# A change to a kernel

A Trainium2 kernel in raw Bass. Each change is traced through the code before it is run; then its result is given, and at the end why.

## The inputs

From the reference program:

~~~python
kernel_name = 'mk_flamingo_gated_d1_seqx_r4_c4e83a'
~~~

The reference program's inputs, by name, type and shape:

~~~text
x: float32 [8, 512, 256]
ctx_1024: float32 [8, 512, 256]
g_xattn: float32 [1]
g_ffn: float32 [1]
L0_xattn_Wq: float32 [256, 256]
L0_xattn_Wk: float32 [256, 256]
L0_xattn_Wv: float32 [256, 256]
L0_xattn_Wo: float32 [256, 256]
L0_ffn_Wg: float32 [256, 8]
L0_ffn_bg: float32 [8]
L0_ffn_W1: float32 [8, 256, 256]
L0_ffn_b1: float32 [8, 256]
L0_ffn_W2: float32 [8, 256, 256]
L0_ffn_b2: float32 [8, 256]
~~~

## The kernel

This version passes the check below. Parts that the changes do not touch are left out, as marked.

~~~python
from contextlib import ExitStack
import concourse.bass as bass
from concourse import mybir
ALU = mybir.AluOpType
ACT = mybir.ActivationFunctionType
AX = mybir.AxisListType
F32 = mybir.dt.float32
BF16 = mybir.dt.bfloat16
I32 = mybir.dt.int32
U32 = mybir.dt.uint32
P = 128
D = 256
KC = D // P
H = 16
EPS = 1e-5
GB = 4
# ... lines 17 to 22 stand in the diff
C_TOK = C_TRI8 + 64
C_NUM = C_TOK + 32
C_BLK = C_NUM + E * 32
C_END = C_BLK + 4
def wait(eng, sem, value):
    if isinstance(value, int) and value <= 0:
        return
    eng.wait_ge(sem, value)
# ... lines 31 to 35 left out
class Steps:
    def __init__(self, eng, sem, call, per_call):
        self.eng, self.sem, self.base, self.per, self.at = eng, sem, call * per_call, per_call, 0
    def then(self, ins, passed=None):
        ins.then_inc(self.sem, 1)
        self.at += 1
        assert self.at <= self.per
        if passed is None:
# ... lines 44 to 50 stand in the diff
    region = P + tokens
    blocks = tiles + E - 1
    x_v = x.rearrange("(p j) d -> p j d", p=P)
    rows = nc.dram_tensor("routed_rows", (E * region, ROW), F32).ap()
    with ExitStack() as stack:
        def sb(name, shape, dt=F32):
            return stack.enter_context(nc.sbuf_tensor("sb_" + name, shape, dt))
        def ps(name, shape):
            return stack.enter_context(nc.psum_tensor("ps_" + name, shape, F32))
# ... lines 60 to 68 stand in the diff
        b2_sb = sb("b2", [P, E, D])
        gates = sb("gates", [P, 2])
        tg = sb("tg", [P, 2])
        tri = sb("tri", [P, P], BF16)
        ones = sb("ones", [P, P], BF16)
        neg_half = sb("neg_half", [P, 2])
        x_sb = sb("x", [P, tiles, D])
        ct = sb("ct", [P, KC, 2, P])
        st = sb("st", [P, 2, 6])
# ... lines 78 to 85 stand in the diff
        qt = sb("qt", [P, 32, H])
        kt = sb("kt", [P, 32, H])
        vt = sb("vt", [P, 32, H])
# ... lines 89 to 95 left out
        at = sb("at", [P, 2, GB, 4, H])
        om = sb("om", [P, 2, H, 32])
        cn = sb("cn", [P, 2, H, H])
        ot = sb("ot", [P, KC, 2, P])
# ... lines 100 to 106 stand in the diff
        lw = sb("lw", [P, 2])
        oh = sb("oh", [P, 2, E])
        oh_b = sb("oh_b", [P, 2, E], BF16)
        base = sb("base", [P, E])
        rb = sb("rb", [P, 2, E])
        tot = sb("tot", [P, 2, E])
# ... lines 113 to 126 left out
        lap_d = sb("lap_d", [P, 2, 32], BF16)
        skip = sb("skip", [P, 64])
# ... lines 129 to 134 left out
        xbt = [sb(f"xbt_{i}", [P, KC, P]) for i in range(2)]
        ht = [sb(f"ht_{i}", [P, KC, P]) for i in range(2)]
        yo = [sb(f"yo_{i}", [P, D]) for i in range(2)]
# ... lines 138 to 154 stand in the diff
        qt_out, kt_out, vt_out = sem("qt_out"), sem("kt_out"), sem("vt_out")
        kb_done, vb_done = sem("kb_done"), sem("vb_done")
        score_done = sem("score_done")
        max_done, sub_done, exp_done = sem("max_done"), sem("sub_done"), sem("exp_done")
        at_done, at_out = sem("at_done"), sem("at_out")
        sum_done, inv_done, rt_done = sem("sum_done"), sem("inv_done"), sem("rt_done")
        av_done = sem("av_done")
# ... lines 162 to 168 stand in the diff
        pad_in = sem("pad_in")
        tab_step, tab_done = sem("tab_step"), sem("tab_done")
# ... lines 171 to 177 left out
        ident = cst[:, C_ID:C_ID + P]
        block = stack.enter_context(nc.Block())
        def slots(eng, pre, slot):
            pre()
            slot(0)
            slot(1)
            with eng.Fori(2, pairs - 1) as k:
                slot(k)
            slot(pairs - 1)
            slot(pairs)
            slot(pairs + 1)
        def has(k, shift):
            return not isinstance(k, int) or 0 <= k + shift < pairs
# ... lines 191 to 198 left out
        def fetch_w1(eng, b, q):
            ex = eng.value_load(tab[0:1, 1, bass.ds(b, 1)], min_val=0, max_val=E - 1)
            wait(eng, gelu_done, b - RING + 1)
# ... lines 202 to 219 stand in the diff
            def load(n):
                if has(n, 1):
                    load_x(n + 1)
# ... lines 223 to 229 stand in the diff
            sp.wait_ge(consts_ok, 1)
            sp.dma_start(rows.rearrange("(e r) w -> r e w", e=E)[0:P],
                         pad_row[:].unsqueeze(1).broadcast_to([P, E, ROW])).then_inc(pad_in, 16)
            sp.dma_start(w2_sb[:], w2).then_inc(late_in, 16)
            sp.dma_start(b2_sb[:].rearrange("p e d -> p (e d)"), b2.partition_broadcast(P)).then_inc(late_in, 16)
# ... lines 235 to 237 left out
            sp.wait_ge(tab_done, 1)
            sp.wait_ge(routed, 32 * pairs)
            sp.wait_ge(pad_in, 16)
            def fetch(b, q, turn):
                row = sp.value_load(tab[0:1, 0, bass.ds(b, 1)], min_val=0, max_val=(E - 1) * region + tokens)
                wait(sp, yf_done, b - RING + 1)
                sp.dma_start(xb[q][:], rows[bass.ds(row, P), :]).then_inc(xb_in[q], 16)
                if not isinstance(b, int) or b >= RING:
                    fetch_w1(sp, b, q)
            block_slots(sp, fetch, 0)
            for i in range(2):
# ... lines 249 to 281 stand in the diff
                                        y[:, T8 * g:T8 * (g + 1), :].rearrange("p t h -> p (t h)"), ident)
# ... lines 283 to 289 stand in the diff
                wait(pe, vt_out, n)
                wait(pe, ot_out, n - 1)
                transpose_y(y_v, 1, vt_done)
            def transpose_q(n):
                pe.wait_ge(yq_out, n + 1)
                pe.wait_ge(kt_out, n + 1)
                wait(pe, at_out, 2 * n - 1)
                transpose_y(y_q, 0, qt_done)
# ... lines 298 to 310 stand in the diff
            def transpose_a(n, more):
                for s in range(2):
# ... lines 313 to 317 left out
                    for g in range(GB):
                        last = pe.transpose(tr[s][:, g * P:(g + 1) * P],
                                            pe_x[:, s, g * P:(g + 1) * P], ident)
# ... lines 321 to 339 stand in the diff
                        last = pe.transpose(tr[1][:, q:q + P],
                                            cn[:, s, 8 * kc:8 * kc + 8, :].rearrange("p h i -> p (h i)"), ident)
                last.then_inc(ot_done, 1)
            def project_o(n, more):
# ... lines 344 to 389 stand in the diff
                    project_q(k + 1)
                    transpose_v(k + 1)
                if has(k, -1):
                    project_o(k - 1, more)
                if has(k, 0):
# ... lines 395 to 427 stand in the diff
                wait(pe, xbt_out, b - 1)
                for kc in range(KC):
                    last = pe.transpose(tr[i][:, kc * P:(kc + 1) * P], xbn[i][:, kc * P:(kc + 1) * P], ident)
                last.then_inc(xbt_done, 1)
            def layer1(b, q, turn):
                i = q % 2
                pe.wait_ge(xbt_out, b + 1)
                pe.wait_ge(w1_in[q], 16 * (turn + 1))
# ... lines 436 to 442 stand in the diff
            def layer2(b, i):
                ex = pe.value_load(tab[0:1, 1, bass.ds(b, 1)], min_val=0, max_val=E - 1)
# ... lines 445 to 458 stand in the diff
            def expert_slot(b, q, turn):
                i = q % 2
                known = isinstance(b, int)
# ... lines 462 to 466 left out
                    transpose_b(b + 2, i)
# ... lines 468 to 477 stand in the diff
                act.copy(qt[:].rearrange("p a b -> p (a b)"), tr[0][:]).then_inc(qt_out, 1)
            def copy_kt(n):
                act.wait_ge(kt_done, n + 1)
                wait(act, kb_done, 2 * n)
                act.copy(kt[:].rearrange("p a b -> p (a b)"), tr[0][:]).then_inc(kt_out, 1)
            def copy_vt(n):
                act.wait_ge(vt_done, n + 1)
                wait(act, vb_done, n)
                act.copy(vt[:].rearrange("p a b -> p (a b)"), tr[1][:]).then_inc(vt_out, 1)
# ... lines 487 to 490 left out
            def spread_k(n, first, end):
                if first == T_DVE:
                    wait(act, score_done, 2 * n)
                    act.wait_ge(kt_out, n + 1)
                last = spread(kb, kt, first, end)
                if end == T8:
                    last.then_inc(kb_done, 1)
            def spread_v(n):
                wait(act, av_done, 2 * n)
                act.wait_ge(vt_out, n + 1)
                spread(vb, vt, 0, T8).then_inc(vb_done, 1)
            def exps(n, s):
                act.wait_ge(sub_done, 2 * n + s + 1)
                act.activation(pe_x[:, s, :], pe_x[:, s, :], ACT.Exp, scale=float(H) ** -0.5).then_inc(exp_done, 1)
            def copy_at(n, s):
                act.wait_ge(at_done, 2 * n + s + 1)
                wait(act, av_done, 2 * n)
                act.copy(at[:, s].rearrange("p g c i -> p (g c) i"),
                         tr[s][:].rearrange("p (q w) -> p q w", w=32)[:, :, 0:H]).then_inc(at_out, 1)
            def copy_ot(n):
# ... lines 511 to 527 stand in the diff
                if has(k, 0):
# ... lines 529 to 537 stand in the diff
                if more:
# ... lines 539 to 553 stand in the diff
                i = q % 2
                known = isinstance(b, int)
                if not known or b < blocks:
# ... lines 557 to 563 stand in the diff
                    copy_xbt(b + 2, i)
                if known and b + 3 < RING:
                    fetch_w1(act, b + 3, b + 3)
            def copy_xbt(b, i):
                act.wait_ge(xbt_done, b + 1)
                wait(act, h_done, b - 1)
                act.copy(xbt[i][:].rearrange("p a b -> p (a b)"), tr[i][:, 0:KC * P]).then_inc(xbt_out, 1)
# ... lines 571 to 577 left out
        def _(dve):
# ... lines 579 to 584 stand in the diff
                for s in range(2):
# ... lines 586 to 608 stand in the diff
                for t in range(T_DVE):
                    last = dve.tensor_scalar(kb[:, :, t, :], kt[:], cst[:, C_MASK + t:C_MASK + t + 1], None, ALU.mult)
# ... lines 611 to 617 stand in the diff
                dve.tensor_tensor(pe_x[:, s, :].rearrange("p (t j) -> p t j", j=H), sv,
                                  mx[:, s, :].unsqueeze(2).broadcast_to([P, 32, H]), ALU.subtract).then_inc(sub_done, 1)
            def sums(n, s):
                dve.wait_ge(exp_done, 2 * n + s + 1)
                dve.tensor_reduce(sm[:, s, :], pe_x[:, s, :].rearrange("p (t j) -> p t j", j=H), AX.X, ALU.add).then_inc(sum_done, 1)
            def invert(n):
                dve.wait_ge(sum_done, 2 * n + 2)
                dve.reciprocal(rs[:], sm[:]).then_inc(inv_done, 1)
# ... lines 626 to 643 stand in the diff
                for s in range(2):
                    last = dve.bn_aggr(xs[:, s, D:D + 2], st1[:, s, :])
                step.then(last)
                dve.tensor_scalar(ve1[:], xs[:, :, D + 1], EPS, None, ALU.add).then_inc(res_var, 1)
                dve.tensor_copy(xs[:, :, D + 2], cst[:, bass.ds(C_TOK + 2 * n, 2)])
            def wide(ap):
                return ap.unsqueeze(1).broadcast_to([P, 2, E])
            def deep(ap):
# ... lines 652 to 661 stand in the diff
                for s in range(2):
                    last = dve.scalar_tensor_tensor(le[:, s, :], lg[:, s, :], lm[:, s:s + 1], cst[:, C_REV:C_REV + E],
                                                    ALU.is_equal, ALU.mult)
                step.then(last)
                step.then(dve.tensor_reduce(lw[:], le[:], AX.X, ALU.max))
                wait(dve, rank_done, n)
                dve.tensor_tensor(oh[:], le[:], deep(lw[:]), ALU.is_equal)
# ... lines 669 to 676 stand in the diff
                dve.wait_ge(rank_read, n + 1)
                dve.tensor_tensor(rb[:, 1, :], rb[:, 1, :], tot[:, 0, :], ALU.add)
                step.then(dve.tensor_tensor(base[:], base[:], tot[:, 0, :], ALU.add))
                dve.tensor_tensor(rb[:], rb[:], oh[:], ALU.mult)
                step.then(dve.tensor_tensor(base[:], base[:], tot[:, 1, :], ALU.add))
                step.then(dve.tensor_reduce(pos[:], rb[:], AX.X, ALU.add))
# ... lines 683 to 688 stand in the diff
                    read_ranks(k - 2)
# ... lines 690 to 719 stand in the diff
                dve.memset(ones[:], 1.0)
                dve.memset(mean_w[:], 1.0 / D)
# ... lines 722 to 755 stand in the diff
            step.then(dve.tensor_reduce(nb[:], nbm[:], AX.X, ALU.add))
            dve.scalar_tensor_tensor(org[:], nb[:], float(P), cst[:, C_BASE:C_BASE + E], ALU.mult, ALU.add)
# ... lines 758 to 761 left out
            def block_number(half, times_p):
                at_c = C_BLK + 2 * half + times_p
                return cst[:, at_c:at_c + 1]
# ... lines 765 to 785 left out
            step.then(dve.tensor_reduce(lap[:], past[:], AX.X, ALU.add))
            for half in range(2):
# ... lines 788 to 794 stand in the diff
                wait(dve, xbt_done, b - 1)
                dve.tensor_scalar(xbn[i][:], xb[q][:, 0:D], xb[q][:, D:D + 1], xb[q][:, D + 1:D + 2],
                                  ALU.subtract, ALU.mult).then_inc(xbn_done, 1)
            def finish(b, q, nth):
                i = q % 2
# ... lines 800 to 806 stand in the diff
                dve.scalar_tensor_tensor(yf[i][:], yo[i][:], tg[:, 1:2], xb[q][:, 0:D], ALU.mult, ALU.add).then_inc(yf_done, 1)
# ... lines 808 to 817 left out
        @block.gpsimd
# ... lines 819 to 824 stand in the diff
                pool.tensor_tensor(xs[:, :, D + 1], ve1[:], neg_half[:], ALU.pow).then_inc(res_pow, 1)
            def divide(n):
                pool.wait_ge(rt_done, n + 1)
                pool.wait_ge(om_done, 2 * n + 2)
# ... lines 829 to 833 left out
            def route(n):
                pool.wait_ge(pos_done, n + 1)
                wait_apart(pool, res_pow, n + 1, passed_pool)
                for s in range(2):
                    pool.indirect_dma_start(rows, bass.IndirectOffsetOnAxis(ap=pos_i[:, s:s + 1], axis=0),
                                            xs[:, s, :], None).then_inc(routed, 16)
# ... lines 840 to 860 stand in the diff
                pool.indirect_dma_start(out, bass.IndirectOffsetOnAxis(ap=tok_i[i][:, 0:1], axis=0),
                                        yf[i][:], None, bounds_check=tokens - 1, oob_is_err=False).then_inc(stored[i], 16)
            block_slots(pool, store, 0)
def kernel(x, ctx_1024, g_xattn, g_ffn, L0_xattn_Wq, L0_xattn_Wk, L0_xattn_Wv, L0_xattn_Wo, L0_ffn_Wg,
# ... lines 865 to 872 left out
    tokens = shape[0] * shape[1]
    tiles = tokens // P
    pairs = tiles // 2
    region = P + tokens
# ... lines 877 to 883 stand in the diff
    w2 = chunked(a["L0_ffn_W2"]).transpose(1, 0, 2, 3)
    p = np.arange(P)
    consts = np.zeros((P, C_END), np.float32)
# ... lines 887 to 891 left out
    consts[:, C_TRI8:C_TRI8 + E * E] = (np.arange(E)[None, :] <= np.arange(E)[:, None]).reshape(-1)
    consts[:, C_TOK:C_TOK + tiles] = tiles * p[:, None] + np.arange(tiles)[None, :]
# ... lines 894 to 901 stand in the diff
    nc = bacc.Bacc("TRN2", target_bir_lowering=False, num_devices=1)
# ... lines 903 to 907 left out
~~~

## The check

Each version is built for the chip and then run in the instruction-level simulator with its race detector on. The run must end, and the outputs must be finite and agree with the reference within bounds. A version can fail by a data race, a semaphore race, a deadlock, NaN or inf, wrong values, a read of memory that it has not written, or a refusal by the build. The simulator fills memory that was never written with NaN and refuses most reads of bytes that still belong to an earlier tile.

## Change 1, to the kernel above

~~~diff
--- before.py
+++ after.py
@@ -17,6 +17,7 @@
 T8 = 8
 T_DVE = 2
 E = 8
+DE = D + E
 RING = 8
 ROW = D + 4
 C_ID, C_TRI, C_MASK, C_REV, C_BASE, C_TRI8 = 0, P, 2 * P, 2 * P + 8, 2 * P + 16, 2 * P + 24
@@ -44,7 +45,7 @@
             self.eng.wait_ge(self.sem, self.base + self.at)
         else:
             wait_apart(self.eng, self.sem, self.base + self.at, passed)
-def flamingo_block(nc, x, ctx_t, g_x, g_f, w_qkvo, wg, bg, w1b, w2, b2, consts, out):
+def flamingo_block(nc, x, x_t, ctx_t, g_x, g_f, w_kv, w_qg, w_o, wo_t, bg, w1b, w2, b2, consts, out):
     tokens = x.shape[0]
     tiles = tokens // P
     pairs = tiles // 2
@@ -60,9 +61,11 @@
         def sem(name):
             return stack.enter_context(nc.semaphore(name))
         cst = sb("cst", [P, C_END])
-        wt = sb("wt", [P, 4, KC, D])
-        wg_sb = sb("wg", [P, KC, E])
-        wg_c = sb("wg_c", [P, KC, E])
+        wkv = sb("wkv", [P, 2, KC, D])
+        wqg = sb("wqg", [P, KC, DE])
+        wqg_c = sb("wqg_c", [P, KC, DE])
+        wo_sb = sb("wo", [P, KC, D])
+        wog = sb("wog", [P, KC, DE])
         mean_w = sb("mean_w", [P, P])
         bg_sb = sb("bg", [P, E])
         w2_sb = sb("w2", [P, E, KC, D])
@@ -78,8 +81,9 @@
         mv = sb("mv", [P, 2, 2])
         ve = sb("ve", [P, 2])
         rstd = sb("rstd", [P, 2])
-        xn = sb("xn", [P, 2, D])
         xt = sb("xt", [P, KC, 2, P])
+        q_n = sb("q_n", [P, 2, D])
+        xg = sb("xg", [P, pairs, 2, E])
         y_q = sb("y_q", [P, 32, H])
         y_k = sb("y_k", [P, 32, H])
         y_v = sb("y_v", [P, 32, H])
@@ -100,7 +104,6 @@
         xs = sb("xs", [P, 2, ROW])
         st1 = sb("st1", [P, 2, 6])
         ve1 = sb("ve1", [P, 2])
-        x1t = sb("x1t", [P, KC, 2, P])
         lg = sb("lg", [P, 2, E])
         lm = sb("lm", [P, 2])
         le = sb("le", [P, 2, E])
@@ -138,17 +141,18 @@
         yf = [sb(f"yf_{i}", [P, D]) for i in range(2)]
         tok_i = [sb(f"tok_i_{i}", [P, 1], U32) for i in range(2)]
         tr = [ps(f"tr{i}", [P, 512]) for i in range(2)]
-        pr = [ps(f"pr{i}", [P, 512]) for i in range(2)]
-        s_ps = ps("s", [P, 1024])
-        o_ps = ps("o", [P, 1024])
+        pr = ps("pr", [P, 1024])
+        so = ps("so", [P, 1024])
+        qg = ps("qg", [P, 1024])
+        rank_ps = qg[:, DE:DE + 4 * E]
         cst_in, gate_in, late_in = sem("cst_in"), sem("gate_in"), sem("late_in")
-        wq_in, wk_in, wv_in, wo_in = sem("wq_in"), sem("wk_in"), sem("wv_in"), sem("wo_in")
-        x_in, ct_in = sem("x_in"), sem("ct_in")
+        wk_in, wv_in, wq_in, wo_in = sem("wk_in"), sem("wv_in"), sem("wq_in"), sem("wo_in")
+        x_in, xt_in, ct_in = sem("x_in"), sem("xt_in"), sem("ct_in")
         setup_step, consts_ok, zero_ok = sem("setup_step"), sem("consts_ok"), sem("zero_ok")
-        tanh_ok, wg_mean, wg_ok = sem("tanh_ok"), sem("wg_mean"), sem("wg_ok")
+        tanh_ok, mean_done, wqg_ok = sem("tanh_ok"), sem("mean_done"), sem("wqg_ok")
+        wog_done, wog_ok = sem("wog_done"), sem("wog_ok")
         passed_dve, passed_pool = sem("passed_dve"), sem("passed_pool")
-        ln_step, ln_var, ln_pow, ln_done = sem("ln_step"), sem("ln_var"), sem("ln_pow"), sem("ln_done")
-        xt_done, xt_out = sem("xt_done"), sem("xt_out")
+        ln_step, ln_var, ln_pow, qn_done = sem("ln_step"), sem("ln_var"), sem("ln_pow"), sem("qn_done")
         q_done, k_done, v_done = sem("q_done"), sem("k_done"), sem("v_done")
         yq_out, yk_out, yv_out = sem("yq_out"), sem("yk_out"), sem("yv_out")
         qt_done, kt_done, vt_done = sem("qt_done"), sem("kt_done"), sem("vt_done")
@@ -162,7 +166,6 @@
         om_done = sem("om_done")
         cn_done, ot_done, ot_out, wo_done = sem("cn_done"), sem("ot_done"), sem("ot_out"), sem("wo_done")
         res_step, res_var, res_pow = sem("res_step"), sem("res_var"), sem("res_pow")
-        x1t_done, x1t_out, lg_done = sem("x1t_done"), sem("x1t_out"), sem("lg_done")
         pick_step, oh_done, rank_done = sem("pick_step"), sem("oh_done"), sem("rank_done")
         pos_step, rank_read, pos_done = sem("pos_step"), sem("rank_read"), sem("pos_done")
         routed = sem("routed")
@@ -202,18 +205,6 @@
             eng.dma_start(w1_sb[q][:], w1b[bass.ds(ex, 1)].rearrange("a p f -> p (a f)")).then_inc(w1_in[q], 16)
         @block.sync
         def _(sp):
-            def pre():
-                sp.dma_start(ct[:].rearrange("p a b c -> p (a b c)"), ctx_t[0]).then_inc(ct_in, 16)
-                sp.dma_start(wt[:, 1], w_qkvo[:, 1]).then_inc(wk_in, 16)
-                sp.dma_start(x_sb[:, 0:2, :], x_v[:, 0:2, :]).then_inc(x_in, 16)
-                sp.dma_start(wt[:, 2], w_qkvo[:, 2]).then_inc(wv_in, 16)
-                sp.dma_start(cst[:], consts).then_inc(cst_in, 16)
-                sp.dma_start(wt[:, 0], w_qkvo[:, 0]).then_inc(wq_in, 16)
-                sp.dma_start(gates[:, 0:1], g_x.partition_broadcast(P)).then_inc(gate_in, 16)
-                sp.dma_start(gates[:, 1:2], g_f.partition_broadcast(P)).then_inc(gate_in, 16)
-                sp.dma_start(wg_sb[:], wg).then_inc(gate_in, 16)
-                sp.dma_start(bg_sb[:], bg.partition_broadcast(P)).then_inc(gate_in, 16)
-                sp.dma_start(wt[:, 3], w_qkvo[:, 3]).then_inc(wo_in, 16)
             def load_x(n):
                 sp.wait_ge(x_in, 16 * n)
                 sp.dma_start(x_sb[:, bass.ds(2 * n, 2), :], x_v[:, bass.ds(2 * n, 2), :]).then_inc(x_in, 16)
@@ -223,7 +214,21 @@
                 sp.wait_ge(v_done, n)
                 sp.dma_start(ct[:].rearrange("p a b c -> p (a b c)"),
                              ctx_t[bass.ds(n, 1)].rearrange("a p f -> p (a f)")).then_inc(ct_in, 16)
-            pre()
+                sp.wait_ge(q_done, n)
+                sp.dma_start(xt[:].rearrange("p a b c -> p (a b c)"),
+                             x_t[bass.ds(n, 1)].rearrange("a p f -> p (a f)")).then_inc(xt_in, 16)
+            sp.dma_start(ct[:].rearrange("p a b c -> p (a b c)"), ctx_t[0]).then_inc(ct_in, 16)
+            sp.dma_start(wkv[:, 0], w_kv[:, 0]).then_inc(wk_in, 16)
+            sp.dma_start(wkv[:, 1], w_kv[:, 1]).then_inc(wv_in, 16)
+            sp.dma_start(wqg[:], w_qg).then_inc(wq_in, 16)
+            sp.dma_start(cst[:], consts).then_inc(cst_in, 16)
+            sp.dma_start(x_sb[:, 0:2, :], x_v[:, 0:2, :]).then_inc(x_in, 16)
+            sp.dma_start(xt[:].rearrange("p a b c -> p (a b c)"), x_t[0]).then_inc(xt_in, 16)
+            sp.dma_start(gates[:, 0:1], g_x.partition_broadcast(P)).then_inc(gate_in, 16)
+            sp.dma_start(gates[:, 1:2], g_f.partition_broadcast(P)).then_inc(gate_in, 16)
+            sp.dma_start(bg_sb[:], bg.partition_broadcast(P)).then_inc(gate_in, 16)
+            sp.dma_start(wo_sb[:], w_o).then_inc(wo_in, 16)
+            sp.dma_start(wog[:, :, 0:D], wo_t).then_inc(wo_in, 16)
             load_x(1)
             load(1)
             load(2)
@@ -249,33 +254,31 @@
                 sp.wait_ge(stored[i], 16 * ((blocks + 1 - i) // 2))
         @block.tensor
         def _(pe):
-            def transpose_x(n):
-                pe.wait_ge(ln_done, n + 1)
-                wait(pe, qt_out, n)
-                for kc in range(KC):
-                    for s in range(2):
-                        q = (kc * 2 + s) * P
-                        last = pe.transpose(tr[0][:, q:q + P], xn[:, s, kc * P:(kc + 1) * P], ident)
-                last.then_inc(xt_done, 1)
-            def project(src, w, bank, done):
+            def project(src, w, dst, width, done):
                 for s in range(2):
                     for kc in range(KC):
-                        last = pe.matmul(pr[bank][:, s * D:(s + 1) * D], lhsT=src[:, kc, s, :],
-                                         rhs=wt[:, w, kc, :], start=(kc == 0), stop=(kc == KC - 1))
+                        last = pe.matmul(dst[:, s * 512:s * 512 + width] if width > D else dst[:, s * D:(s + 1) * D],
+                                         lhsT=src[:, kc, s, :], rhs=w[:, kc, :],
+                                         start=(kc == 0), stop=(kc == KC - 1))
                 last.then_inc(done, 1)
+            def pr_read(n, out_sem):
+                if isinstance(n, int) and n < 3:
+                    wait(pe, out_sem, n)
+                else:
+                    pe.wait_ge(res_step, 3 * (n - 3) + 1)
             def project_k(n):
                 pe.wait_ge(ct_in, 16 * (n + 1))
+                pr_read(n, yk_out)
+                project(ct, wkv[:, 0], pr[:, 512:1024], D, k_done)
+            def project_v(n):
+                pr_read(n, yv_out)
+                project(ct, wkv[:, 1], pr[:, 0:512], D, v_done)
+            def project_q(n):
+                pe.wait_ge(xt_in, 16 * (n + 1))
+                wait(pe, qn_done, n)
                 wait(pe, yq_out, n)
-                wait(pe, oh_done, n - 2)
-                project(ct, 1, 1, k_done)
-            def project_v(n):
-                wait(pe, yv_out, n)
                 wait(pe, rank_read, n - 2)
-                project(ct, 2, 0, v_done)
-            def project_q(n):
-                pe.wait_ge(xt_out, n + 1)
-                pe.wait_ge(yk_out, n + 1)
-                project(xt, 0, 1, q_done)
+                project(xt, wqg_c, qg, DE, q_done)
             def transpose_y(y, bank, done):
                 for g in range(GB):
                     last = pe.transpose(tr[bank][:, g * P:(g + 1) * P],
@@ -283,7 +286,7 @@
                 last.then_inc(done, 1)
             def transpose_k(n):
                 pe.wait_ge(yk_out, n + 1)
-                pe.wait_ge(xt_out, n + 1)
+                wait(pe, qt_out, n)
                 transpose_y(y_k, 0, kt_done)
             def transpose_v(n):
                 pe.wait_ge(yv_out, n + 1)
@@ -298,13 +301,15 @@
             def scores(n):
                 pe.wait_ge(qt_out, n + 1)
                 pe.wait_ge(kb_done, 2 * n + 2)
-                wait(pe, sub_done, 2 * n)
+                if isinstance(n, int) and n == 0:
+                    pe.wait_ge(zero_ok, 1)
+                wait(pe, om_done, 2 * n)
                 for s in range(2):
                     for g in range(GB):
                         for c in range(4):
                             i = (g * 4 + c) * 2 + s
                             q = s * 512 + g * P
-                            last = pe.matmul(s_ps[32 * c:32 * c + H, q:q + P], lhsT=qt[:, i, :],
+                            last = pe.matmul(so[32 * c:32 * c + H, q:q + P], lhsT=qt[:, i, :],
                                              rhs=kb[:, i, :, :].rearrange("p t j -> p (t j)"),
                                              start=True, stop=True)
                     last.then_inc(score_done, 1)
@@ -321,19 +326,17 @@
                     last.then_inc(at_done, 1)
             def values(n, s):
                 pe.wait_ge(vb_done, n + 1)
-                wait(pe, om_done, 2 * n)
                 pe.wait_ge(at_out, 2 * n + s + 1)
                 for g in range(GB):
                     for c in range(4):
                         i = (g * 4 + c) * 2 + s
                         q = s * 512 + g * P
-                        last = pe.matmul(o_ps[32 * c:32 * c + H, q:q + P], lhsT=at[:, s, g, c, :],
+                        last = pe.matmul(so[32 * c:32 * c + H, q:q + P], lhsT=at[:, s, g, c, :],
                                          rhs=vb[:, i, :, :].rearrange("p t h -> p (t h)"),
                                          start=True, stop=True)
                 last.then_inc(av_done, 1)
             def transpose_o(n):
                 pe.wait_ge(cn_done, n + 1)
-                wait(pe, x1t_out, n)
                 for kc in range(KC):
                     for s in range(2):
                         q = (kc * 2 + s) * P
@@ -344,46 +347,27 @@
                 pe.wait_ge(ot_out, n + 1)
                 if more:
                     pe.wait_ge(yv_out, n + 3)
-                wait(pe, rank_read, n)
-                project(ot, 3, 0, wo_done)
-            def transpose_x1(n, halves):
-                pe.wait_ge(res_step, 3 * n + 1)
-                pe.wait_ge(at_out, halves)
-                for kc in range(KC):
-                    for s in range(2):
-                        q = (kc * 2 + s) * P
-                        last = pe.transpose(tr[1][:, q:q + P], xs[:, s, kc * P:(kc + 1) * P], ident)
-                last.then_inc(x1t_done, 1)
-            def logits(n, more):
-                pe.wait_ge(x1t_out, n + 1)
-                if more:
-                    pe.wait_ge(yq_out, n + 3)
-                wait(pe, oh_done, n)
-                for s in range(2):
-                    for kc in range(KC):
-                        last = pe.matmul(pr[1][:, s * E:(s + 1) * E], lhsT=x1t[:, kc, s, :],
-                                         rhs=wg_c[:, kc, :], start=(kc == 0), stop=(kc == KC - 1))
-                last.then_inc(lg_done, 1)
+                    pe.wait_ge(yk_out, n + 3)
+                project(ot, wog, pr, DE, wo_done)
             def ranks(n):
                 pe.wait_ge(oh_done, n + 1)
                 rhs = oh_b[:].rearrange("p s e -> p (s e)")
-                pe.matmul(pr[0][:, 0:2 * E], lhsT=tri[:], rhs=rhs, start=True, stop=True)
-                pe.matmul(pr[0][:, 2 * E:4 * E], lhsT=ones[:], rhs=rhs, start=True, stop=True).then_inc(rank_done, 1)
+                pe.matmul(rank_ps[:, 0:2 * E], lhsT=tri[:], rhs=rhs, start=True, stop=True)
+                pe.matmul(rank_ps[:, 2 * E:4 * E], lhsT=ones[:], rhs=rhs, start=True, stop=True).then_inc(rank_done, 1)
             def slot(k):
                 more = has(k, 1)
-                first = isinstance(k, int) and k == 0
                 if isinstance(k, int) and k == 1:
                     pe.wait_ge(consts_ok, 1)
-                    pe.wait_ge(wo_in, 16)
+                if more:
+                    project_k(k + 1)
                 if has(k, 0):
                     scores(k)
                 if has(k, -2):
                     ranks(k - 2)
-                if more:
-                    transpose_x(k + 1)
-                    project_k(k + 1)
                 if has(k, -1):
                     transpose_o(k - 1)
+                if isinstance(k, int) and k == 0:
+                    pe.wait_ge(wog_ok, 1)
                 if more:
                     project_v(k + 1)
                     transpose_k(k + 1)
@@ -395,33 +379,31 @@
                     transpose_a(k, more)
                 if more:
                     transpose_q(k + 1)
-                if first:
-                    pe.wait_ge(wg_ok, 1)
                 if has(k, 0):
                     values(k, 0)
-                if has(k, -1):
-                    transpose_x1(k - 1, 2 * k + 2 if has(k, 0) else 2 * pairs)
-                if has(k, 0):
                     values(k, 1)
-                if has(k, -1):
-                    logits(k - 1, more)
             def pre():
                 pe.wait_ge(wk_in, 16)
                 project_k(0)
+                pe.wait_ge(wq_in, 16)
+                pe.wait_ge(zero_ok, 1)
+                for kc in range(KC):
+                    last = pe.matmul(qg[:, 0:DE], lhsT=mean_w[:], rhs=wqg[:, kc, :], start=(kc == 0), stop=(kc == KC - 1))
+                last.then_inc(mean_done, 1)
                 pe.wait_ge(wv_in, 16)
                 project_v(0)
                 pe.wait_ge(cst_in, 16)
-                transpose_x(0)
                 transpose_k(0)
-                pe.wait_ge(wq_in, 16)
+                pe.wait_ge(wqg_ok, 1)
                 project_q(0)
                 transpose_v(0)
+                pe.wait_ge(wo_in, 32)
+                for hc in range(KC):
+                    for kc in range(KC):
+                        last = pe.matmul(pr[:, hc * E:(hc + 1) * E], lhsT=wo_sb[:, kc, hc * P:(hc + 1) * P],
+                                         rhs=wqg_c[:, kc, D:DE], start=(kc == 0), stop=(kc == KC - 1))
+                last.then_inc(wog_done, 1)
                 transpose_q(0)
-                pe.wait_ge(gate_in, 64)
-                pe.wait_ge(zero_ok, 1)
-                for kc in range(KC):
-                    last = pe.matmul(o_ps[:, 0:E], lhsT=mean_w[:], rhs=wg_sb[:, kc, :], start=(kc == 0), stop=(kc == KC - 1))
-                last.then_inc(wg_mean, 1)
             slots(pe, pre, slot)
             def transpose_b(b, i):
                 pe.wait_ge(xbn_done, b + 1)
@@ -436,7 +418,7 @@
                 wait(pe, gelu_done, b - 1)
                 for ic in range(KC):
                     for kc in range(KC):
-                        last = pe.matmul(pr[i][:, ic * P:(ic + 1) * P],
+                        last = pe.matmul(pr[:, 512 * i + ic * P:512 * i + (ic + 1) * P],
                                          lhsT=w1_sb[q][:, kc * D + ic * P:kc * D + (ic + 1) * P],
                                          rhs=xbt[i][:, kc, :], start=(kc == 0), stop=(kc == KC - 1))
                 last.then_inc(h_done, 1)
@@ -445,14 +427,14 @@
                 pe.wait_ge(gelu_done, b + 1)
                 wait(pe, yb_done, b - 1)
                 for ic in range(KC):
-                    last = pe.matmul(o_ps[:, 512 * i:512 * i + D], lhsT=ht[i][:, ic, :],
+                    last = pe.matmul(so[:, 512 * i:512 * i + D], lhsT=ht[i][:, ic, :],
                                      rhs=w2_sb[:, bass.ds(ex, 1), ic, :].rearrange("p a d -> p (a d)"),
                                      start=(ic == 0), stop=(ic == KC - 1))
                 last.then_inc(y_done, 1)
             pe.wait_ge(late_in, 32)
             pe.wait_ge(tab_done, 1)
             pe.wait_ge(lap_done, 1)
-            pe.matmul(s_ps[:, 0:64], lhsT=ones[:], rhs=lap_d[:].rearrange("p a b -> p (a b)"),
+            pe.matmul(qg[:, 0:64], lhsT=ones[:], rhs=lap_d[:].rearrange("p a b -> p (a b)"),
                       start=True, stop=True).then_inc(lap_spread, 1)
             transpose_b(0, 0)
             transpose_b(1, 1)
@@ -468,10 +450,13 @@
             block_slots(pe, expert_slot, 1)
         @block.scalar
         def _(act):
-            def copy_xt(n):
-                act.wait_ge(xt_done, n + 1)
-                wait(act, q_done, n)
-                act.copy(xt[:].rearrange("p a b c -> p (a b c)"), tr[0][:]).then_inc(xt_out, 1)
+            def scale_q(n):
+                act.wait_ge(q_done, n + 1)
+                act.wait_ge(ln_pow, n + 1)
+                wait(act, yq_out, n)
+                for s in range(2):
+                    last = act.activation(q_n[:, s, :], qg[:, 512 * s:512 * s + D], ACT.Copy, scale=rstd[:, s:s + 1])
+                last.then_inc(qn_done, 1)
             def copy_qt(n):
                 act.wait_ge(qt_done, n + 1)
                 wait(act, score_done, 2 * n)
@@ -511,17 +496,10 @@
                 act.wait_ge(ot_done, n + 1)
                 wait(act, wo_done, n)
                 act.copy(ot[:].rearrange("p a b c -> p (a b c)"), tr[1][:]).then_inc(ot_out, 1)
-            def copy_x1t(n):
-                act.wait_ge(x1t_done, n + 1)
-                wait(act, lg_done, n)
-                act.copy(x1t[:].rearrange("p a b c -> p (a b c)"), tr[1][:]).then_inc(x1t_out, 1)
             def slot(k):
                 more = has(k, 1)
                 if has(k, 0):
                     spread_v(k)
-                if more:
-                    copy_xt(k + 1)
-                if has(k, 0):
                     exps(k, 0)
                 if has(k, -1):
                     copy_ot(k - 1)
@@ -529,9 +507,10 @@
                     exps(k, 1)
                 if more:
                     copy_kt(k + 1)
-                    spread_k(k + 1, T_DVE, 5)
+                    spread_k(k + 1, T_DVE, 4)
+                    scale_q(k + 1)
                     copy_vt(k + 1)
-                    spread_k(k + 1, 5, 6)
+                    spread_k(k + 1, 4, 6)
                 if has(k, 0):
                     copy_at(k, 0)
                     copy_at(k, 1)
@@ -539,15 +518,14 @@
                     spread_k(k + 1, 6, 7)
                     copy_qt(k + 1)
                     spread_k(k + 1, 7, T8)
-                if has(k, -1):
-                    copy_x1t(k - 1)
             def pre():
-                copy_xt(0)
                 copy_kt(0)
-                spread_k(0, T_DVE, T8)
+                spread_k(0, T_DVE, 5)
+                scale_q(0)
+                spread_k(0, 5, T8)
+                copy_vt(0)
                 copy_qt(0)
-                copy_vt(0)
-                act.wait_ge(gate_in, 64)
+                act.wait_ge(gate_in, 48)
                 act.activation(tg[:], gates[:], ACT.Tanh).then_inc(tanh_ok, 1)
             slots(act, pre, slot)
             def expert_slot(b, q, turn):
@@ -557,7 +535,7 @@
                     act.wait_ge(h_done, b + 1)
                     wait(act, y_done, b - 1)
                     for ic in range(KC):
-                        last = act.activation(ht[i][:, ic, :], pr[i][:, ic * P:(ic + 1) * P], ACT.Gelu,
+                        last = act.activation(ht[i][:, ic, :], pr[:, 512 * i + ic * P:512 * i + (ic + 1) * P], ACT.Gelu,
                                               bias=w1_sb[q][:, KC * D + ic:KC * D + ic + 1])
                     last.then_inc(gelu_done, 1)
                 if not known or b + 2 < blocks:
@@ -579,6 +557,7 @@
             def stats_x(n):
                 step = Steps(dve, ln_step, n, 2)
                 dve.wait_ge(x_in, 16 * (n + 1))
+                wait(dve, ln_pow, n)
                 for s in range(2):
                     last = dve.bn_stats(st[:, s, :], x_sb[:, bass.ds(2 * n + s, 1), :].rearrange("p a d -> p (a d)"))
                 step.then(last, passed_dve)
@@ -586,23 +565,24 @@
                     last = dve.bn_aggr(mv[:, s, :], st[:, s, :])
                 step.then(last)
                 dve.tensor_scalar(ve[:], mv[:, :, 1], EPS, None, ALU.add).then_inc(ln_var, 1)
-            def norm_x(n):
-                dve.wait_ge(ln_pow, n + 1)
-                wait(dve, xt_done, n)
-                for s in range(2):
-                    last = dve.tensor_scalar(xn[:, s, :], x_sb[:, bass.ds(2 * n + s, 1), :].rearrange("p a d -> p (a d)"),
-                                             mv[:, s, 0:1], rstd[:, s:s + 1], ALU.subtract, ALU.mult)
-                last.then_inc(ln_done, 1)
-            def turn_qk(n, done, done_t, y, bank, out_sem):
-                dve.wait_ge(done, n + 1)
-                wait(dve, done_t, n)
-                dve.transpose(y[:].rearrange("p t h -> p h t"),
-                              pr[bank][:].rearrange("p (s h i) -> p h s i", s=2, h=H)).then_inc(out_sem, 1)
+            def turn_k(n):
+                dve.wait_ge(k_done, n + 1)
+                wait(dve, kt_done, n)
+                dve.transpose(y_k[:].rearrange("p t h -> p h t"),
+                              pr[:, 512:1024].rearrange("p (s h i) -> p h s i", s=2, h=H)).then_inc(yk_out, 1)
             def turn_v(n):
                 dve.wait_ge(v_done, n + 1)
                 wait(dve, vt_done, n)
                 dve.transpose(y_v[:].rearrange("p t j -> p j t"),
-                              pr[0][:].rearrange("p (s h j) -> p j s h", s=2, h=H)).then_inc(yv_out, 1)
+                              pr[:, 0:512].rearrange("p (s h j) -> p j s h", s=2, h=H)).then_inc(yv_out, 1)
+            def turn_q(n):
+                dve.wait_ge(q_done, n + 1)
+                dve.tensor_copy(xg[:, bass.ds(n, 1)].rearrange("p a s e -> p (a s) e"),
+                                qg[:].rearrange("p (s c) -> p s c", s=2)[:, :, D:DE])
+                dve.wait_ge(qn_done, n + 1)
+                wait(dve, qt_done, n)
+                dve.transpose(y_q[:].rearrange("p t h -> p h t"),
+                              q_n[:].rearrange("p s (h i) -> p h s i", h=H)).then_inc(yq_out, 1)
             def spread_k(n):
                 dve.wait_ge(kt_out, n + 1)
                 wait(dve, score_done, 2 * n)
@@ -611,7 +591,7 @@
                 last.then_inc(kb_done, 1)
             def shift(n, s):
                 dve.wait_ge(score_done, 2 * n + s + 1)
-                sv = s_ps[:, 512 * s:512 * (s + 1)].rearrange("p (t j) -> p t j", j=H)
+                sv = so[:, 512 * s:512 * (s + 1)].rearrange("p (t j) -> p t j", j=H)
                 dve.tensor_reduce(mx[:, s, :], sv, AX.X, ALU.max).then_inc(max_done, 1)
                 wait(dve, at_done, 2 * n)
                 dve.wait_ge(max_done, 2 * n + s + 1)
@@ -626,18 +606,19 @@
                 dve.wait_ge(inv_done, n + 1)
                 wait(dve, cn_done, n)
                 dve.transpose(rt[:].rearrange("p s t -> p (s t)"), rs[:].rearrange("p s t -> p (s t)")).then_inc(rt_done, 1)
-            def turn_o(n):
+            def turn_o(n, s):
                 wait(dve, cn_done, n)
-                for s in range(2):
-                    dve.wait_ge(av_done, 2 * n + s + 1)
-                    dve.transpose(om[:, s], o_ps[:, 512 * s:512 * (s + 1)].rearrange("p (t h) -> p h t", h=H)).then_inc(om_done, 1)
+                dve.wait_ge(av_done, 2 * n + s + 1)
+                dve.transpose(om[:, s], so[:, 512 * s:512 * (s + 1)].rearrange("p (t h) -> p h t", h=H)).then_inc(om_done, 1)
             def residual(n):
                 step = Steps(dve, res_step, n, 3)
                 dve.wait_ge(wo_done, n + 1)
                 wait(dve, routed, 32 * n)
-                wait(dve, x1t_done, n)
-                step.then(dve.scalar_tensor_tensor(xs[:, :, 0:D], pr[0][:].rearrange("p (s d) -> p s d", s=2), tg[:, 0:1],
-                                                   x_sb[:, bass.ds(2 * n, 2), :], ALU.mult, ALU.add))
+                pr_s = pr[:].rearrange("p (s c) -> p s c", s=2)
+                dve.scalar_tensor_tensor(xs[:, :, 0:D], pr_s[:, :, 0:D], tg[:, 0:1],
+                                         x_sb[:, bass.ds(2 * n, 2), :], ALU.mult, ALU.add)
+                step.then(dve.scalar_tensor_tensor(lg[:], pr_s[:, :, D:DE], tg[:, 0:1],
+                                                   xg[:, bass.ds(n, 1)].rearrange("p a s e -> p (a s) e"), ALU.mult, ALU.add))
                 for s in range(2):
                     last = dve.bn_stats(st1[:, s, :], xs[:, s, 0:D])
                 step.then(last, passed_dve)
@@ -652,10 +633,9 @@
                 return ap.unsqueeze(2).broadcast_to([P, 2, E])
             def pick(n):
                 step = Steps(dve, pick_step, n, 4)
-                dve.wait_ge(lg_done, n + 1)
                 dve.wait_ge(res_pow, n + 1)
                 for s in range(2):
-                    last = dve.scalar_tensor_tensor(lg[:, s, :], pr[1][:, s * E:(s + 1) * E], xs[:, s, D + 1:D + 2],
+                    last = dve.scalar_tensor_tensor(lg[:, s, :], lg[:, s, :], xs[:, s, D + 1:D + 2],
                                                     bg_sb[:], ALU.mult, ALU.add)
                 step.then(last)
                 step.then(dve.tensor_reduce(lm[:], lg[:], AX.X, ALU.max))
@@ -669,8 +649,8 @@
                 dve.tensor_tensor(oh_b[:], le[:], deep(lw[:]), ALU.is_equal).then_inc(oh_done, 1)
             def read_ranks(n):
                 dve.wait_ge(rank_done, n + 1)
-                dve.tensor_copy(tot[:].rearrange("p s e -> p (s e)"), pr[0][:, 2 * E:4 * E])
-                dve.tensor_tensor(rb[:], pr[0][:, 0:2 * E].rearrange("p (s e) -> p s e", s=2), wide(base[:]),
+                dve.tensor_copy(tot[:].rearrange("p s e -> p (s e)"), rank_ps[:, 2 * E:4 * E])
+                dve.tensor_tensor(rb[:], rank_ps[:, 0:2 * E].rearrange("p (s e) -> p s e", s=2), wide(base[:]),
                                   ALU.add).then_inc(rank_read, 1)
             def place(n):
                 step = Steps(dve, pos_step, n, 3)
@@ -683,6 +663,9 @@
                 dve.tensor_copy(pos_i[:], pos[:]).then_inc(pos_done, 1)
             def slot(k):
                 more = has(k, 1)
+                if more:
+                    stats_x(k + 1)
+                    turn_k(k + 1)
                 if has(k, 0):
                     shift(k, 0)
                 if has(k, -2):
@@ -690,30 +673,25 @@
                 if has(k, 0):
                     shift(k, 1)
                 if more:
-                    turn_qk(k + 1, k_done, kt_done, y_k, 1, yk_out)
-                if has(k, 2):
-                    stats_x(k + 2)
+                    turn_v(k + 1)
                 if has(k, 0):
                     sums(k, 0)
-                if more:
-                    turn_v(k + 1)
                 if has(k, -2):
                     place(k - 2)
                 if has(k, 0):
                     sums(k, 1)
                     invert(k)
                 if more:
-                    turn_qk(k + 1, q_done, qt_done, y_q, 1, yq_out)
-                if has(k, 2):
-                    norm_x(k + 2)
-                if more:
+                    turn_q(k + 1)
                     spread_k(k + 1)
                 if has(k, -1):
                     residual(k - 1)
                 if has(k, 0):
-                    turn_o(k)
+                    turn_o(k, 0)
                 if has(k, -1):
                     pick(k - 1)
+                if has(k, 0):
+                    turn_o(k, 1)
             def pre():
                 step = Steps(dve, setup_step, 0, 3)
                 dve.memset(neg_half[:], -0.5)
@@ -722,34 +700,28 @@
                 dve.memset(xs[:], 0.0)
                 dve.memset(tab_f[:], 0.0)
                 dve.memset(pad_row[:], 0.0)
-                dve.memset(s_ps[:], 0.0)
-                step.then(dve.memset(o_ps[:], 0.0))
+                step.then(dve.memset(so[:], 0.0))
                 dve.memset(pad_row[:, D + 2:D + 3], 2.0 * tokens)
                 dve.sem_inc(zero_ok, 1)
+                turn_k(0)
+                dve.wait_ge(wq_in, 16)
+                dve.wait_ge(mean_done, 1)
+                dve.tensor_tensor(wqg_c[:], wqg[:], qg[:, 0:DE].unsqueeze(1).broadcast_to([P, KC, DE]),
+                                  ALU.subtract).then_inc(wqg_ok, 1)
                 stats_x(0)
-                norm_x(0)
-                turn_qk(0, k_done, kt_done, y_k, 1, yk_out)
                 turn_v(0)
                 dve.wait_ge(cst_in, 16)
-                turn_qk(0, q_done, qt_done, y_q, 1, yq_out)
                 spread_k(0)
-                stats_x(1)
-                norm_x(1)
+                turn_q(0)
                 dve.tensor_copy(tri[:], cst[:, C_TRI:C_TRI + P])
                 step.then(dve.tensor_copy(base[:], cst[:, C_BASE:C_BASE + E]))
                 dve.sem_inc(consts_ok, 1)
-                dve.wait_ge(gate_in, 64)
+                dve.wait_ge(wo_in, 32)
+                dve.wait_ge(wog_done, 1)
+                dve.tensor_copy(wog[:, :, D:DE], pr[:, 0:KC * E].rearrange("p (c e) -> p c e", c=KC)).then_inc(wog_ok, 1)
+                dve.wait_ge(gate_in, 48)
                 dve.wait_ge(tanh_ok, 1)
-                dve.wait_ge(wg_mean, 1)
-                dve.tensor_tensor(wg_c[:], wg_sb[:], o_ps[:, 0:E].unsqueeze(1).broadcast_to([P, KC, E]),
-                                  ALU.subtract).then_inc(wg_ok, 1)
-            pre()
-            slot(0)
-            slot(1)
-            with dve.Fori(2, pairs - 2) as k:
-                slot(k)
-            for k in range(pairs - 2, pairs + 2):
-                slot(k)
+            slots(dve, pre, slot)
             step = Steps(dve, tab_step, 0, 15)
             step.then(dve.tensor_tensor(nbm[:], base[:].unsqueeze(2).broadcast_to([P, E, 32]),
                                         cst[:, C_NUM:C_NUM + E * 32].rearrange("p (e m) -> p e m", e=E), ALU.is_gt))
@@ -788,7 +760,7 @@
                 last = dve.tensor_scalar(lap_d[:, half], cst[:, C_ID:C_ID + 32], lap[:, half:half + 1], None, ALU.mult)
             last.then_inc(lap_done, 1)
             dve.wait_ge(lap_spread, 1)
-            step.then(dve.tensor_scalar(skip[:], s_ps[:, 0:64], block_number(0, 0), 2.0 * tokens, ALU.is_gt, ALU.mult))
+            step.then(dve.tensor_scalar(skip[:], qg[:, 0:64], block_number(0, 0), 2.0 * tokens, ALU.is_gt, ALU.mult))
             def norm_b(b, q, turn):
                 i = q % 2
                 dve.wait_ge(xb_in[q], 16 * (turn + 1))
@@ -800,7 +772,7 @@
                 ex = dve.value_load(tab[0:1, 1, bass.ds(b, 1)], min_val=0, max_val=E - 1)
                 dve.wait_ge(y_done, b + 1)
                 wait(dve, stored[i], 16 * nth)
-                dve.tensor_tensor(yo[i][:], o_ps[:, 512 * i:512 * i + D],
+                dve.tensor_tensor(yo[i][:], so[:, 512 * i:512 * i + D],
                                   b2_sb[:, bass.ds(ex, 1), :].rearrange("p a d -> p (a d)"), ALU.add).then_inc(yb_done, 1)
                 dve.tensor_tensor(tok_i[i][:], xb[q][:, D + 2:D + 3], skip[:, bass.ds(b, 1)], ALU.add)
                 dve.wait_ge(yb_done, b + 1)
@@ -819,6 +791,7 @@
         def _(pool):
             def pow_x(n):
                 pool.wait_ge(ln_var, n + 1)
+                wait(pool, qn_done, n)
                 pool.tensor_tensor(rstd[:], ve[:], neg_half[:], ALU.pow).then_inc(ln_pow, 1)
             def pow_x1(n):
                 pool.wait_ge(res_var, n + 1)
@@ -840,21 +813,16 @@
             def slot(k):
                 if has(k, -1):
                     divide(k - 1)
-                if has(k, 2):
-                    pow_x(k + 2)
+                if has(k, 1):
+                    pow_x(k + 1)
                 if has(k, -2):
                     route(k - 2)
                 if has(k, -1):
                     pow_x1(k - 1)
-            pool.wait_ge(zero_ok, 1)
-            pow_x(0)
-            pow_x(1)
-            slot(0)
-            slot(1)
-            with pool.Fori(2, pairs - 2) as k:
-                slot(k)
-            for k in range(pairs - 2, pairs + 2):
-                slot(k)
+            def pre():
+                pool.wait_ge(zero_ok, 1)
+                pow_x(0)
+            slots(pool, pre, slot)
             def store(b, q, turn):
                 i = q % 2
                 wait_apart(pool, yf_done, b + 1, passed_pool)
@@ -877,7 +845,9 @@
     def chunked(w):
         return np.moveaxis(w.reshape(w.shape[:-2] + (KC, P, w.shape[-1])), -3, -2)
     ctx_t = a["ctx_1024"].reshape(P, pairs, 2, KC, P).transpose(1, 4, 3, 2, 0).reshape(pairs, P, KC * 2 * P)
-    w_qkvo = np.stack([chunked(a[f"L0_xattn_W{n}"].T) for n in "qkvo"], axis=1)
+    x_t = a["x"].reshape(P, pairs, 2, KC, P).transpose(1, 4, 3, 2, 0).reshape(pairs, P, KC * 2 * P)
+    w_kv = np.stack([chunked(a[f"L0_xattn_W{n}"].T) for n in "kv"], axis=1)
+    w_qg = chunked(np.concatenate([a["L0_xattn_Wq"].T, a["L0_ffn_Wg"]], axis=1))
     w1 = chunked(a["L0_ffn_W1"]).reshape(E, P, KC * D)
     b1 = a["L0_ffn_b1"].reshape(E, KC, P).transpose(0, 2, 1)
     w1b = np.concatenate([w1, b1], axis=2)
@@ -894,8 +864,9 @@
     consts[:, C_NUM:C_NUM + E * 32] = (region * np.arange(E)[:, None] + P + P * np.arange(32)[None, :]).reshape(-1)
     consts[:, C_BLK:C_BLK + 4] = np.stack([p, P * p, p + 32, P * (p + 32)], axis=1)
     ins = {
-        "x_in": a["x"].reshape(tokens, D), "ctx_in": ctx_t, "gx_in": a["g_xattn"], "gf_in": a["g_ffn"],
-        "wqkvo_in": w_qkvo, "wg_in": chunked(a["L0_ffn_Wg"]), "bg_in": a["L0_ffn_bg"], "w1_in_": w1b,
+        "x_in": a["x"].reshape(tokens, D), "xt_in_": x_t, "ctx_in": ctx_t, "gx_in": a["g_xattn"], "gf_in": a["g_ffn"],
+        "wkv_in": w_kv, "wqg_in": w_qg, "wo_in_": chunked(a["L0_xattn_Wo"]),
+        "wot_in": chunked(a["L0_xattn_Wo"].T), "bg_in": a["L0_ffn_bg"], "w1_in_": w1b,
         "w2_in": w2, "b2_in": a["L0_ffn_b2"].reshape(-1), "consts_in": consts,
     }
     ins = {k: np.ascontiguousarray(v) for k, v in ins.items()}
~~~

### Trace

1. Hunks in order.
- DE=264. Signature and weights change: `wkv`, `wqg`, `wqg_c`, `wo_sb`, `wog`.
- `xn`, `x1t` and `wg` go; `q_n` and `xg` come.
- PSUM: `tr` 2 banks, `pr` 2, `so` 2 (scores and values share it), `qg` 2, with `rank_ps` at qg columns 264:296.
- Semaphores: `xt_in`, `mean_done`, `wqg_ok`, `wog_done`, `wog_ok` and `qn_done` are new.
- SP: `xt` is loaded from DRAM already transposed; gate_in totals 48, wo_in 32.
- PE: `project` takes a destination and width; `pr_read` is new; transpose_x, transpose_x1 and logits go; slot order changes.
- ACT: `scale_q` replaces copy_xt; copy_x1t goes.
- DVE: norm_x goes; turn_k, turn_q, split turn_o and residual are new forms; it now uses `slots`.
- Pool: one pow_x per slot, one pair ahead.
- Host: x_t, w_kv, w_qg and both forms of Wo.

2. Space. PSUM is 2+2+2+2 = 8 banks, exactly full. A 264-column fp32 output is 1056 bytes, starting at column 0 or 512, so it stays in one bank. Ranks end at column 296 of qg bank 0. SBUF grows by a few KiB (weights about +4, x1t -2, xg at most 1); the total cannot be formed, but growth is small.

3. Algebra. `wqg_c` is W minus its column mean, so raw x times it equals (x-mean)W; `scale_q` applies rstd. For gates, logits = rstd1*(x·wg_c + tg·o·Wo·wg_c) + bg. The wog matmul has lhsT `wo_sb[:, kc, hc * P:...]` with output features on partitions (chunked Wo), contracted with `wqg_c[:, kc, D:DE]`: hidden row hc, expert column. It lands in pr 0:16 and is copied as "(c e)". `wot_in` is chunked Wo.T, as before. The ins order matches the new signature. x_t uses the ctx permutation, and token p*tiles+2n+s agrees with `x_v`.

4. Setup on PE. project_k(0) goes to pr bank 1. The mean matmul waits wq_in 16 and zero_ok, after the mean_w memset. project_v(0) goes to bank 0. project_q(0) waits wqg_ok, so DVE has finished reading qg. Could the wog matmul overwrite V(0) in pr bank 0? transpose_v(0) comes first and waits yv_out 1, after turn_v(0)'s read. project_v(1) follows `pe.wait_ge(wog_ok, 1)`. project_k(1) comes before that wait, but writes bank 1.

5. Does setup cycle? DVE: turn_k(0), wqg_c, stats_x(0), turn_v(0), spread_k(0), turn_q(0), wog copy. turn_q(0) needs qn_done 1, hence q_done 1 (wqg_ok, already given) and ln_pow 1 (pool after ln_var 1). ACT reaches scale_q(0) after copy_kt(0) and a spread. No edge points back. SP issues both Wo transfers before load(1) blocks on v_done 1 and q_done 1.

6. pr across slots. project_k(n) for n=1,2 waits yk_out n; for n=3 in slot 2, `res_step` ≥ 1, residual(0). Pair 0's output was written in slot 1, and residual(0) is in DVE slot 1, so that wait is met. The first step is attached to the lg operation, later than the xs operation on the strict FIFO Vector queue; both read pr. turn_k(2) and turn_v(2) precede residual(0) on DVE. Middle n=10: res_step ≥ 22 = 3·7+1, residual(7). project_o(0) waits yv_out 3 and yk_out 3, pair 2 read.

7. At the end there is no `more`: what protects residual(pairs-3) from project_o(pairs-2) in slot pairs-1? project_o waits ot_out, behind cn_done, behind om_done of turn_o(pairs-2), which DVE issues after residual(pairs-3). The next trip is identical one pair later.

8. `so`. scores(n) waits om_done 2n: both banks of pair n-1 read. values(n,s) waits at_out 2n+s+1, which descends from exp_done and sub_done of that half. values(n,1) writes bank 1 while turn_o(n,0) reads bank 0: different banks. Rows outside 32c:32c+16 keep the memset zeros; scores(0) waits zero_ok.

9. `qg`. project_q(n) waits qn_done n (ACT read), yq_out n (the xg copy is earlier on DVE) and rank_read n-2. n=3: rank_read ≥ 1, the rank(0) written in the same slot 2. Could ranks(k-2) wipe q(k)? scores(k) ran first on PE and waited qt_out k+1, behind yq_out k+1. In slots pairs and pairs+1, ranks(n) waits oh_done n+1; pick(n) follows read_ranks(n-1) on DVE. Closed.

10. Simultaneous reads of qg remain. After q_done, turn_q's `tensor_copy` reads columns D:DE of both banks, while scale_q reads columns 0:D of the same banks; nothing orders them. The Trainium skill's PSUM page says ScalarE-read with VectorE-read in one bank and quadrant collides on silicon. In steady state DVE often arrives later, after sums and invert, but no wait enforces that. Both accesses are reads, so no bytes change. The check is the simulator's race detector, and the printed text does not say that it counts two reads as a conflict. This stays an open risk.

11. tr banks. transpose_k(n) waits qt_out n, so tr[0] is free. transpose_o lost x1t_out; the last tr[1] reader is now copy_at(n,1), and values(n,1) waited at_out 2n+2 earlier on PE. transpose_v waits ot_out n-1. The waits before transpose_a lie in left-out lines.

12. Small buffers. rstd: pow_x(n) waits qn_done n. ve: stats_x(n) waits ln_pow n. q_n: scale_q waits yq_out n. y_q: turn_q waits qt_done n. xt: SP waits q_done n. lg: written by residual, with res_step waited before pick. ACT Copy with a [P,1] scale: the scalar page allows pointer scale operands. Every VectorE instruction here has at most one PSUM tensor input.

13. Does slot k cycle? DVE opens with stats_x(k+1), needing ln_pow k+1 from pool slot k-1. turn_k needs project_k, which needs residual(k-2) of DVE slot k-1. pow_x(k+1) sits behind divide(k-1), whose printed waits are slot k-1 products. scale_q(k+1) needs q_done, needing rank_read k-1, from read_ranks(k-2) between the shifts. copy_vt comes after scale_q; transpose_v comes after project_q. spread_k quarters 2-4, 4-6, 6-7, 7-8 still give one kb_done from ACT. Residual has exactly three steps.

14. Tail. `lap` uses qg[:,0:64] after the final ranks were read (tab_done). Expert halves use pr and so at 512i, 256 wide, after residual and turn_o.

15. Forecast: the printed waits cover every write against every read. The riskiest new access is qg shared by q, gate columns and ranks; `wait(pe, rank_read, n - 2)` with the qn_done and yq_out waits closes its writes. What remains is the ACT/DVE read pair of step 10, possible only as a bank conflict. A pass is expected.

Verdict before the run: it passes the check (chance of passing: 77 in 100).

### Result

The version failed with a data race.

~~~text
PsumBankConflict: PSUM bank conflict (core 0): Activation READ(ps_qg) and the earlier DVE READ(ps_qg) both use PSUM bank 6, partitions 0-31, and nothing orders them: the earlier instruction is DVE instruction #19 and engine Activation is only synchronized with DVE instructions through #15.
Prior Instruction I-2819 : DVE TensorCopy wait:S[q_done]>=1 out=[dt.float32@sb_xg_set:[[256, 128], [1, 16]]] in=[dt.float32@ps_qg_set+256:[[1024, 128], [512, 2], [1, 8]]] 
Current Instruction I-2299 : ACT Activation wait:S[ln_pow]>=1 out=[dt.float32@sb_q_n_set:[[512, 128], [1, 256]]] in=[dt.float32@ps_qg_set:[[1024, 128], [1, 256]], 0, dt.float32@sb_rstd_set:[[2, 128], [1, 1]], 0] func=ActivationFunctionType.Copy 
~~~

## Trying a fix

Step 10 found this pair: DVE I-2819 is the `tensor_copy` into `xg` after `q_done`, ACT I-2299 the `scale_q` read; both use `ps_qg` bank 6. ACT is synchronized only through DVE #15, the copy is #19. The copy must follow `qn_done`, already awaited one line later.

~~~diff
--- before.py
+++ after.py
@@ -578,7 +578,7 @@
             def turn_q(n):
                 dve.wait_ge(q_done, n + 1)
+                dve.wait_ge(qn_done, n + 1)
                 dve.tensor_copy(xg[:, bass.ds(n, 1)].rearrange("p a s e -> p (a s) e"),
                                 qg[:].rearrange("p (s c) -> p s c", s=2)[:, :, D:DE])
-                dve.wait_ge(qn_done, n + 1)
                 wait(dve, qt_done, n)
                 dve.transpose(y_q[:].rearrange("p t h -> p h t"),
~~~

`qn_done` is raised by the second activation of `scale_q`, so both bank reads by ACT precede the DVE copy. The copy still precedes the transpose that raises `yq_out`, which `project_q` awaits before rewriting `qg`. The next ACT read follows that projection. The wait only moves ahead of the copy, which raises no semaphore, so no new cycle arises. Other pairs on `pr`, `so`, `qg` and `tr` look ordered; a fault hidden behind this early stop or in a left-out line is the remaining risk. Chance of passing: 86 in 100.

The patched version passed the check.

The run confirms that the moved wait closes the reported pair and that the check finds no other fault; the patched version was not run on a chip. The patch cures the fault and keeps the whole change. It gives up the overlap of the `xg` copy with both `scale_q` reads. The kept `q_done` wait is now implied by `qn_done`. The opposite order would also separate the reads: ACT would wait for the copy, which would then have to raise a semaphore, as it raises none now.

## Why change 1 failed

The deciding rule is on the Trainium skill's PSUM page: engines are kept apart per bank and quadrant, reads against reads included, and disjoint columns do not help. The simulator enforces it. If the reads overlap on a chip, the page measured error 1004 and mostly wrong data; this kernel was not run there. Before the change there was no `qg`: ACT read only `tr` in this phase, and DVE alone read the projections in `pr`.

The trace in hindsight. Step 10 found the exact pair, then judged it wrongly: "Both accesses are reads, so no bytes change." The PSUM page that it cites measured that colliding readers mostly get wrong data, ScalarE-read with VectorE-read included. The rule was reason enough to expect a failure.

Its remark that DVE often arrives later in steady state gave no ordering and did not look at setup. There, `scale_q(0)` waits only for `q_done` and `ln_pow`, while `turn_q(0)` starts its copy on `q_done`, so the pair is already open at n=0.

Step 9 closed `qg` for the writes of PE only. Step 15 named the read pair again, but rested its forecast of a pass on "every write against every read" and set the missing order aside as "possible only as a bank conflict". The recounts of 264 columns, eight banks and `res_step` ≥ 22 hold.

To carry over. When a change gives one PSUM bank × quadrant two readers on ScalarE and VectorE, check that the waits order those reads, directly or through other instructions; disjoint columns and read-only access do not make them safe.
